# A hand-synchronised DLRM tower: one-hot and gathered embedding lookups, Gram-matrix interactions, and a three-layer MLP over four batch tiles

A Trainium2 kernel in raw Bass, reviewed for correctness before it was run.

## The reference

~~~python
import numpy as np
import jax
import jax.numpy as jnp
def _softmax(x, axis=-1):
    return jax.nn.softmax(x, axis=axis)
def _gelu(x):
    return jax.nn.gelu(x, approximate=True)
def _silu(x):
    return jax.nn.silu(x)
def _sigmoid(x):
    return jax.nn.sigmoid(x)
def _layernorm(x, axis=-1, eps=1e-05):
    m = jnp.mean(x, axis=axis, keepdims=True)
    v = jnp.var(x, axis=axis, keepdims=True)
    return (x - m) / jnp.sqrt(v + eps)
def _scatter_add(tgt, idx, src, axis=0):
    return tgt.at[idx].add(src)
def _segment_sum(src, seg, n):
    return jax.ops.segment_sum(src, seg, n)
kernel_name = 'mk_dlrm_tower_d1_rec_r8_892607'
def setup_inputs(seed: int=0):
    np.random.seed(seed)
    _w = jnp.asarray
    def _rec_inputs():
        import jax
        import jax.numpy as jnp
        _tk = jax.random.key(seed)
        ids = jnp.stack([jax.random.randint(jax.random.fold_in(_tk, 200 + f), (512,), 0, v, jnp.int32) for f, v in enumerate([1000, 1250, 12500, 1250, 12500, 1000, 125000, 1000, 12500, 1250, 12500, 1000, 1250, 1250, 1250, 1250, 1250, 12500, 1000, 1250, 1000, 1250, 1000, 1000, 1000, 1000])], axis=1)
        tbl_0 = 0.05 * jax.random.normal(jax.random.fold_in(_tk, 500 + 0), (1000, 128), jnp.float32)
        tbl_1 = 0.05 * jax.random.normal(jax.random.fold_in(_tk, 500 + 1), (1250, 128), jnp.float32)
        tbl_2 = 0.05 * jax.random.normal(jax.random.fold_in(_tk, 500 + 2), (12500, 128), jnp.float32)
        tbl_3 = 0.05 * jax.random.normal(jax.random.fold_in(_tk, 500 + 3), (1250, 128), jnp.float32)
        tbl_4 = 0.05 * jax.random.normal(jax.random.fold_in(_tk, 500 + 4), (12500, 128), jnp.float32)
        tbl_5 = 0.05 * jax.random.normal(jax.random.fold_in(_tk, 500 + 5), (1000, 128), jnp.float32)
        tbl_6 = 0.05 * jax.random.normal(jax.random.fold_in(_tk, 500 + 6), (125000, 128), jnp.float32)
        tbl_7 = 0.05 * jax.random.normal(jax.random.fold_in(_tk, 500 + 7), (1000, 128), jnp.float32)
        tbl_8 = 0.05 * jax.random.normal(jax.random.fold_in(_tk, 500 + 8), (12500, 128), jnp.float32)
        tbl_9 = 0.05 * jax.random.normal(jax.random.fold_in(_tk, 500 + 9), (1250, 128), jnp.float32)
        tbl_10 = 0.05 * jax.random.normal(jax.random.fold_in(_tk, 500 + 10), (12500, 128), jnp.float32)
        tbl_11 = 0.05 * jax.random.normal(jax.random.fold_in(_tk, 500 + 11), (1000, 128), jnp.float32)
        tbl_12 = 0.05 * jax.random.normal(jax.random.fold_in(_tk, 500 + 12), (1250, 128), jnp.float32)
        tbl_13 = 0.05 * jax.random.normal(jax.random.fold_in(_tk, 500 + 13), (1250, 128), jnp.float32)
        tbl_14 = 0.05 * jax.random.normal(jax.random.fold_in(_tk, 500 + 14), (1250, 128), jnp.float32)
        tbl_15 = 0.05 * jax.random.normal(jax.random.fold_in(_tk, 500 + 15), (1250, 128), jnp.float32)
        tbl_16 = 0.05 * jax.random.normal(jax.random.fold_in(_tk, 500 + 16), (1250, 128), jnp.float32)
        tbl_17 = 0.05 * jax.random.normal(jax.random.fold_in(_tk, 500 + 17), (12500, 128), jnp.float32)
        tbl_18 = 0.05 * jax.random.normal(jax.random.fold_in(_tk, 500 + 18), (1000, 128), jnp.float32)
        tbl_19 = 0.05 * jax.random.normal(jax.random.fold_in(_tk, 500 + 19), (1250, 128), jnp.float32)
        tbl_20 = 0.05 * jax.random.normal(jax.random.fold_in(_tk, 500 + 20), (1000, 128), jnp.float32)
        tbl_21 = 0.05 * jax.random.normal(jax.random.fold_in(_tk, 500 + 21), (1250, 128), jnp.float32)
        tbl_22 = 0.05 * jax.random.normal(jax.random.fold_in(_tk, 500 + 22), (1000, 128), jnp.float32)
        tbl_23 = 0.05 * jax.random.normal(jax.random.fold_in(_tk, 500 + 23), (1000, 128), jnp.float32)
        tbl_24 = 0.05 * jax.random.normal(jax.random.fold_in(_tk, 500 + 24), (1000, 128), jnp.float32)
        tbl_25 = 0.05 * jax.random.normal(jax.random.fold_in(_tk, 500 + 25), (1000, 128), jnp.float32)
        _rk = jax.random.fold_in(_tk, 7)
        r_dense_features = -0.000520686 + 1.00062 * jax.random.normal(jax.random.fold_in(_rk, 101), (512, 128), jnp.float32)
        W_top1 = 0.0405887 * jax.random.normal(jax.random.fold_in(_tk, 801), (607, 512), jnp.float32)
        W_top2 = 0.0441942 * jax.random.normal(jax.random.fold_in(_tk, 802), (512, 256), jnp.float32)
        W_top3 = 0.0625 * jax.random.normal(jax.random.fold_in(_tk, 803), (256, 1), jnp.float32)
        b_top1 = jnp.zeros((512,), jnp.float32)
        b_top2 = jnp.zeros((256,), jnp.float32)
        return (r_dense_features, ids, tbl_0, tbl_1, tbl_2, tbl_3, tbl_4, tbl_5, tbl_6, tbl_7, tbl_8, tbl_9, tbl_10, tbl_11, tbl_12, tbl_13, tbl_14, tbl_15, tbl_16, tbl_17, tbl_18, tbl_19, tbl_20, tbl_21, tbl_22, tbl_23, tbl_24, tbl_25, W_top1, b_top1, W_top2, b_top2, W_top3)
    r_dense_features, ids, tbl_0, tbl_1, tbl_2, tbl_3, tbl_4, tbl_5, tbl_6, tbl_7, tbl_8, tbl_9, tbl_10, tbl_11, tbl_12, tbl_13, tbl_14, tbl_15, tbl_16, tbl_17, tbl_18, tbl_19, tbl_20, tbl_21, tbl_22, tbl_23, tbl_24, tbl_25, W_top1, b_top1, W_top2, b_top2, W_top3 = _rec_inputs()
    def _L0_rec_setup():
        import jax, jax.numpy as jnp
        import numpy as np
        NUM_SPARSE = 26
        EMBED_DIM = 128
        BATCH = 2048
        key = jax.random.key(seed)
        k1, k2 = jax.random.split(key)
        dense_features = jax.random.normal(k1, (BATCH, EMBED_DIM), dtype=jnp.float32)
        sparse_features = jax.random.normal(k2, (BATCH, NUM_SPARSE, EMBED_DIM), dtype=jnp.float32)
        return {'dense_features': dense_features, 'sparse_features': sparse_features}
    _L0_rec_all = _L0_rec_setup()
    _L0_rec_in = {k: v for k, v in _L0_rec_all.items() if k in ()}
    del _L0_rec_all
    return {'r_dense_features': r_dense_features, 'ids': ids, 'tbl_0': tbl_0, 'tbl_1': tbl_1, 'tbl_2': tbl_2, 'tbl_3': tbl_3, 'tbl_4': tbl_4, 'tbl_5': tbl_5, 'tbl_6': tbl_6, 'tbl_7': tbl_7, 'tbl_8': tbl_8, 'tbl_9': tbl_9, 'tbl_10': tbl_10, 'tbl_11': tbl_11, 'tbl_12': tbl_12, 'tbl_13': tbl_13, 'tbl_14': tbl_14, 'tbl_15': tbl_15, 'tbl_16': tbl_16, 'tbl_17': tbl_17, 'tbl_18': tbl_18, 'tbl_19': tbl_19, 'tbl_20': tbl_20, 'tbl_21': tbl_21, 'tbl_22': tbl_22, 'tbl_23': tbl_23, 'tbl_24': tbl_24, 'tbl_25': tbl_25, 'W_top1': W_top1, 'b_top1': b_top1, 'W_top2': W_top2, 'b_top2': b_top2, 'W_top3': W_top3}
def reference(r_dense_features, ids, tbl_0, tbl_1, tbl_2, tbl_3, tbl_4, tbl_5, tbl_6, tbl_7, tbl_8, tbl_9, tbl_10, tbl_11, tbl_12, tbl_13, tbl_14, tbl_15, tbl_16, tbl_17, tbl_18, tbl_19, tbl_20, tbl_21, tbl_22, tbl_23, tbl_24, tbl_25, W_top1, b_top1, W_top2, b_top2, W_top3):
    import jax
    import jax.numpy as jnp
    def _L0_rec_ref(dense_features, sparse_features):
        import jax, jax.numpy as jnp
        import numpy as np
        NUM_SPARSE = 26
        EMBED_DIM = 128
        BATCH = 2048
        F = NUM_SPARSE + 1
        combined = jnp.concatenate([dense_features[:, None, :], sparse_features], axis=1)
        interactions = jnp.einsum('bfd,bgd->bfg', combined, combined)
        iu, ju = jnp.triu_indices(F, k=1)
        interactions_flat = interactions[:, iu, ju]
        return jnp.concatenate([dense_features, interactions_flat], axis=1)
    e = jnp.stack([tbl_0[ids[:, 0]], tbl_1[ids[:, 1]], tbl_2[ids[:, 2]], tbl_3[ids[:, 3]], tbl_4[ids[:, 4]], tbl_5[ids[:, 5]], tbl_6[ids[:, 6]], tbl_7[ids[:, 7]], tbl_8[ids[:, 8]], tbl_9[ids[:, 9]], tbl_10[ids[:, 10]], tbl_11[ids[:, 11]], tbl_12[ids[:, 12]], tbl_13[ids[:, 13]], tbl_14[ids[:, 14]], tbl_15[ids[:, 15]], tbl_16[ids[:, 16]], tbl_17[ids[:, 17]], tbl_18[ids[:, 18]], tbl_19[ids[:, 19]], tbl_20[ids[:, 20]], tbl_21[ids[:, 21]], tbl_22[ids[:, 22]], tbl_23[ids[:, 23]], tbl_24[ids[:, 24]], tbl_25[ids[:, 25]]], axis=1)
    z = _L0_rec_ref(r_dense_features, e)
    z = z.reshape(z.shape[0], -1)
    h = jnp.concatenate([z, r_dense_features], axis=1)
    h = jnp.maximum(h @ W_top1 + b_top1, 0.0)
    h = jnp.maximum(h @ W_top2 + b_top2, 0.0)
    y = h @ W_top3
    return y
_drawn_inputs = setup_inputs
def setup_inputs(seed=0):
    import zlib
    import numpy as np
    out = dict(_drawn_inputs(seed))
    spreads = {'b_top1': (0.0, 0.1), 'b_top2': (0.0, 0.1)}
    factors = {}
    for name, (base, spread) in spreads.items():
        noise = np.random.default_rng([zlib.crc32(name.encode()), seed]).standard_normal(out[name].shape)
        drawn = base * np.exp(spread * noise) if base else spread * noise
        out[name] = jnp.asarray(drawn.astype(out[name].dtype))
    for name, factor in factors.items():
        out[name] = (out[name] * factor).astype(out[name].dtype)
    return out
~~~

## The kernel

A first version; none has passed the check yet.

The kernel computes the whole tower in one pass on raw engine blocks with explicit semaphores. Seven 1000-row tables are looked up by a one-hot matmul on a hi/lo fp32r split, and the other nineteen are fetched by indirect DMA and transposed on the PE. Four samples at a time go through one matmul whose diagonal blocks are their pairwise interactions. These are packed so that layer 1 contracts them against a weight tile that is zero outside the upper triangle. Tiles are software-pipelined over two transpose banks, two MLP banks and a four-bank Gram area.

~~~python
import concourse.bass as bass
from concourse import mybir
from contextlib import ExitStack
fp32 = mybir.dt.float32
fp32r = mybir.dt.float32r
int32 = mybir.dt.int32
ALU = mybir.AluOpType
ACT = mybir.ActivationFunctionType
P = 128
D = 128
TABLES = 26
F = TABLES + 1
TILES = 4
BATCH = TILES * P
ONE_HOT = [18, 20, 22, 23, 24, 25, 0]
ROWS = 1000
CH = 8
RP = ROWS // CH
GATHER = [i for i in range(TABLES) if i not in ONE_HOT]
NG = len(GATHER)
GROUPS = [(2, 1, 4), (6, 1, 4), (10, 1, 4), (14, 1, 4), (18, 2, 3)]
GROUP_AT = [sum(n for _, _, n in GROUPS[:g]) for g in range(len(GROUPS))]
assert [f + s * i for f, s, n in GROUPS for i in range(n)] == [i + 1 for i in GATHER]
Q = 32
SPG = 4
GB = 7
GROUPS_PER_ROUND = 16
ROUNDS = P // (SPG * GROUPS_PER_ROUND)
ROW_BUFS = 3
N1, N2 = 512, 256
C1, C2 = N1 // P, N2 // P
PAIRS = F * (F - 1) // 2
PAIR_LOADS = sum(((f + 1) % GB > 0) + (-(-(f + 1) // GB) < SPG) for f in range(F - 1))
def pair_row(f, g):
    return D + f * F - f * (f + 1) // 2 + g - f - 1
def load_pairs(sp, f, w_pairs, w_top1, loaded):
    k, g0 = divmod(f + 1, GB)
    loads = 0
    if g0:
        n = min(GB, F - GB * k) - g0
        r = pair_row(f, f + 1)
        sp.dma_start(w_pairs[Q * k + f:Q * k + f + 1, g0:g0 + n, :],
                     w_top1[r:r + n, :].rearrange("(o g) n -> o g n", o=1)).then_inc(loaded, 16)
        k += 1
        loads += 1
    if k < SPG:
        r = pair_row(f, GB * k)
        sp.dma_start(w_pairs[Q * k + f:P:Q, :, :],
                     w_top1[r:r + GB * (SPG - k), :].rearrange("(k g) n -> k g n", g=GB)).then_inc(loaded, 16)
        loads += 1
    return loads
def dlrm_tower(nc, A, out):
    ctx = ExitStack()
    with ctx:
        def sb(name, shape, dt=fp32):
            return ctx.enter_context(nc.sbuf_tensor(name, shape, dt))
        def sem(name):
            return ctx.enter_context(nc.semaphore(name))
        ids = sb("ids_i", [P, TILES * TABLES], int32)
        ids_f = sb("ids_f", [P, TILES * TABLES])
        ids_T = sb("ids_T", [TABLES, BATCH], fp32r)
        ident = sb("ident", [P, P])
        ident_r = sb("ident_r", [TABLES, TABLES], fp32r)
        row_of = sb("row_of", [P, CH])
        dense = sb("dense", [P, TILES, D])
        dense_T = sb("dense_T", [D, TILES, P])
        rows = sb("rows", [P, NG, ROW_BUFS, D])
        feat = sb("feat", [D, TILES, P, Q])
        RAWS, SPLITS = 3, 2
        table = sb("table", [RP, RAWS, CH * D])
        table_hi = sb("table_hi", [RP, SPLITS, CH * D], fp32r)
        table_lo = sb("table_lo", [RP, SPLITS, CH * D], fp32r)
        ids_all = sb("ids_all", [P, SPLITS, BATCH])
        one_hot = sb("one_hot", [RP, SPLITS, CH, BATCH], fp32r)
        pairs = sb("pairs", [P, GB, TILES, SPG, P // SPG])
        w_pairs = sb("w_pairs", [P, GB, N1])
        w_dense = sb("w_dense", [P, 2, N1])
        w2 = sb("w2", [P, C1, N2])
        rows8 = sb("rows8", [C1 + 2 * C2, P])
        cols8 = sb("cols8", [P, C1 + 2 * C2])
        h1 = sb("h1", [P, C1, P])
        h2 = sb("h2", [P, C2, P])
        y = sb("y", [1, BATCH])
        ps_gram = ctx.enter_context(nc.psum_tensor("ps_gram", [P, GROUPS_PER_ROUND, P], fp32))
        ps_x = [ctx.enter_context(nc.psum_tensor(f"ps_x{b}", [P, 512], fp32)) for b in range(2)]
        ps_l = [ctx.enter_context(nc.psum_tensor(f"ps_l{b}", [P, 512], fp32)) for b in range(2)]
        s_ids = sem("s_ids")
        s_small = sem("s_small")
        s_dense = sem("s_dense")
        s_w1 = sem("s_w1")
        s_wd = sem("s_wd")
        s_w2 = sem("s_w2")
        s_raw = [sem(f"s_raw{b}") for b in range(RAWS)]
        s_rows = [[sem(f"s_rows{t}_{g}") for g in range(len(GROUPS))] for t in range(TILES)]
        s_out = sem("s_out")
        s_memz = sem("s_memz")
        s_ident = sem("s_ident")
        s_zero = sem("s_zero")
        s_idsf = sem("s_idsf")
        s_idsT = sem("s_idsT")
        s_bc = sem("s_bc")
        s_hi = sem("s_hi")
        s_lo = sem("s_lo")
        s_oh = sem("s_oh")
        s_x = sem("s_x")
        s_xfree = [sem(f"s_xfree{b}") for b in range(2)]
        s_wds = sem("s_wds")
        s_gram = sem("s_gram")
        s_pk_act = sem("s_pk_act")
        s_pk_dve = sem("s_pk_dve")
        s_l = [sem(f"s_l{b}") for b in range(2)]
        s_lfree = [sem(f"s_lfree{b}") for b in range(2)]
        uses = [("dense",)] + [("look", i) for i in range(len(ONE_HOT))]
        uses += [("rows", t, g) for t in range(TILES) for g in range(len(GROUPS))]
        use_of = {u: n for n, u in enumerate(uses)}
        def bank_of(use):
            return use_of[use] % 2
        def wait_bank(eng, use):
            n = use_of[use]
            if n >= 2:
                eng.wait_ge(s_xfree[n % 2], n // 2)
        def wait_feat(eng, t):
            n = use_of[("rows", t, len(GROUPS) - 1)]
            eng.wait_ge(s_xfree[n % 2], n // 2 + 1)
            eng.wait_ge(s_xfree[1 - n % 2], (n + 1) // 2)
        BC = [len(range(b, len(ONE_HOT), 2)) for b in range(2)]
        def l_done(b, t, layer):
            return 1 + t * (3 - b) + layer
        def l_before(b, t, layer):
            return BC[b] + l_done(b, t, layer) - 1
        def feat_fields(t, f, step, n):
            return feat[:, t, :, f:f + step * (n - 1) + 1:step].rearrange("d p f -> d f p")
        block = ctx.enter_context(nc.Block())
        @block.sync
        def _(sp):
            sp.dma_start(ids[:, :], A["ids"].rearrange("(p t) f -> p (t f)", t=TILES)).then_inc(s_ids, 16)
            sp.dma_start(dense[:, :, :], A["r_dense_features"].rearrange("(p t) d -> p t d", t=TILES))\
              .then_inc(s_dense, 16)
            sp.dma_start(rows8[0:C1, :], A["b_top1"].rearrange("(c p) -> c p", p=P)).then_inc(s_small, 16)
            sp.dma_start(rows8[C1:C1 + C2, :], A["b_top2"].rearrange("(c p) -> c p", p=P)).then_inc(s_small, 16)
            sp.dma_start(rows8[C1 + C2:C1 + 2 * C2, :], A["W_top3"].rearrange("(c p) o -> c (p o)", p=P))\
              .then_inc(s_small, 16)
            for i, tb in enumerate(ONE_HOT):
                if i >= RAWS:
                    sp.wait_ge(s_lo, i - RAWS + 1)
                sp.dma_start(table[:, i % RAWS, :], A[f"tbl_{tb}"].rearrange("(p c) d -> p (c d)", c=CH))\
                  .then_inc(s_raw[i % RAWS], 16)
                if i == RAWS - 1:
                    for half, r0 in enumerate((0, D + PAIRS)):
                        sp.dma_start(w_dense[:, half, :], A["W_top1"][r0:r0 + D, :]).then_inc(s_wd, 16)
                    sp.wait_ge(s_zero, 1)
                if i >= RAWS - 1:
                    n = len(ONE_HOT) - RAWS + 1
                    for f in range(i - RAWS + 1, F - 1, n):
                        load_pairs(sp, f, w_pairs, A["W_top1"], s_w1)
            sp.dma_start(w2[:, :, :], A["W_top2"].rearrange("(c p) n -> p c n", p=P)).then_inc(s_w2, 16)
            sp.wait_ge(s_lfree[0], l_before(0, TILES - 1, 3) + 1)
            sp.dma_start(out.rearrange("(a b) c -> a (b c)", a=1), y[:, :]).then_inc(s_out, 16)
            sp.wait_ge(s_out, 16)
        @block.gpsimd
        def _(pool):
            pool.memset(ident[:, :], 0.0).then_inc(s_memz, 1)
            pool.wait_ge(s_memz, 1)
            pool.affine_select(out=ident[:, :], in_=ident[:, :], compare_op=ALU.not_equal, fill=1.0,
                               base=0, pattern=[[-1, P]], channel_multiplier=1).then_inc(s_ident, 1)
            pool.iota(row_of[:, :], pattern=[[1, CH]], base=0, channel_multiplier=CH,
                      allow_small_or_imprecise_dtypes=True).then_inc(s_ident, 1)
            pool.wait_ge(s_ids, 16)
            for t in range(TILES):
                if t >= ROW_BUFS:
                    pool.wait_ge(s_x, use_of[("rows", t - ROW_BUFS, len(GROUPS) - 1)] + 1)
                for g, (_, _, n) in enumerate(GROUPS):
                    for at in range(GROUP_AT[g], GROUP_AT[g] + n):
                        col = t * TABLES + GATHER[at]
                        pool.indirect_dma_start(
                            rows[:, at, t % ROW_BUFS, :], None, A[f"tbl_{GATHER[at]}"],
                            bass.IndirectOffsetOnAxis(ap=ids[:, col:col + 1], axis=0),
                        ).then_inc(s_rows[t][g], 16)
        def evac_rows(eng, copy, t, g):
            f, step, n = GROUPS[g]
            use = ("rows", t, g)
            eng.wait_ge(s_x, use_of[use] + 1)
            src = ps_x[bank_of(use)][:, 0:n * P].rearrange("d (f p) -> d f p", p=P)
            copy(feat_fields(t, f, step, n), src).then_inc(s_xfree[bank_of(use)], 1)
        def pack(eng, copy, t, h, quadrants, done):
            eng.wait_ge(s_gram, ROUNDS * t + h + 1)
            for j in quadrants:
                for k in range(SPG):
                    n = min(GB, F - GB * k)
                    m = GROUPS_PER_ROUND
                    src = ps_gram[Q * j:Q * j + Q, :, F * j + GB * k:F * j + GB * k + n]
                    last = copy(pairs[Q * k:Q * k + Q, 0:n, t, j, m * h:m * h + m],
                                src.rearrange("f m g -> f g m"))
            last.then_inc(done, 1)
        @block.scalar
        def _(act):
            def copy(dst, src):
                return act.activation(dst, src, ACT.Copy)
            act.wait_ge(s_ident, 1)
            copy(ident_r[:, :], ident[0:TABLES, 0:TABLES]).then_inc(s_idsT, 1)
            act.wait_ge(s_l[0], 1)
            copy(cols8[:, :], ps_l[0][:, 0:C1 + 2 * C2]).then_inc(s_lfree[0], 1)
            act.wait_ge(s_l[1], 1)
            copy(ids_T[:, :], ps_l[1][0:TABLES, :]).then_inc(s_lfree[1], 1)
            def ids_out(i):
                act.wait_ge(s_bc, i + 1)
                if i >= SPLITS:
                    act.wait_ge(s_oh, CH * (i - SPLITS + 1))
                copy(ids_all[:, i % SPLITS, :], ps_l[i % 2][:, :]).then_inc(s_lfree[i % 2], 1)
            def split_hi(i):
                act.wait_ge(s_raw[i % RAWS], 16 * (i // RAWS + 1))
                if i >= SPLITS:
                    act.wait_ge(s_x, use_of[("look", i - SPLITS)] + 1)
                copy(table_hi[:, i % SPLITS, :], table[:, i % RAWS, :]).then_inc(s_hi, 1)
            def looked_out(i):
                use = ("look", i)
                act.wait_ge(s_x, use_of[use] + 1)
                dst = feat[:, :, :, ONE_HOT[i] + 1]
                copy(dst, ps_x[bank_of(use)][:, :].rearrange("d (t p) -> d t p", t=TILES))\
                    .then_inc(s_xfree[bank_of(use)], 1)
            ids_out(0)
            split_hi(0)
            ids_out(1)
            split_hi(1)
            for i in range(len(ONE_HOT)):
                if i + 2 < len(ONE_HOT):
                    ids_out(i + 2)
                looked_out(i)
                if i + 2 < len(ONE_HOT):
                    split_hi(i + 2)
            for g in range(1, len(GROUPS), 2):
                evac_rows(act, copy, 0, g)
            act.wait_ge(s_lfree[0], 1)
            for t in range(TILES):
                nxt = t + 1 < TILES
                pack(act, copy, t, 0, (2, 3), s_pk_act)
                if nxt:
                    evac_rows(act, copy, t + 1, 1)
                pack(act, copy, t, 1, (2, 3), s_pk_act)
                act.wait_ge(s_l[1], l_done(1, t, 1))
                for c in range(2):
                    last = act.activation(h1[:, 2 + c, :], ps_l[1][:, c * P:c * P + P], ACT.Relu,
                                          bias=cols8[:, 2 + c:3 + c])
                last.then_inc(s_lfree[1], 1)
                act.wait_ge(s_l[1], l_done(1, t, 2))
                act.activation(h2[:, 1, :], ps_l[1][:, 0:P], ACT.Relu,
                               bias=cols8[:, C1 + 1:C1 + 2]).then_inc(s_lfree[1], 1)
                if nxt:
                    evac_rows(act, copy, t + 1, 3)
        @block.vector
        def _(dve):
            def copy(dst, src):
                return dve.tensor_copy(dst, src)
            dve.memset(w_pairs[:, :, :], 0.0).then_inc(s_zero, 1)
            dve.wait_ge(s_ids, 16)
            copy(ids_f[:, :], ids[:, :]).then_inc(s_idsf, 1)
            dve.wait_ge(s_x, use_of[("dense",)] + 1)
            src = ps_x[0][:, :].rearrange("d (t p) -> d t p", t=TILES)
            for t in range(TILES):
                copy(dense_T[:, t, :].rearrange("d (j m) -> d j m", j=SPG),
                     src[:, t, :].rearrange("d (m j) -> d j m", j=SPG))
            copy(feat[:, :, :, 0], src)\
                .then_inc(s_xfree[0], 1)
            for i in range(len(ONE_HOT)):
                b = i % SPLITS
                dve.wait_ge(s_hi, i + 1)
                if i >= SPLITS:
                    dve.wait_ge(s_x, use_of[("look", i - SPLITS)] + 1)
                dve.tensor_tensor(table_lo[:, b, :], table[:, i % RAWS, :], table_hi[:, b, :].bitcast(fp32),
                                  ALU.subtract).then_inc(s_lo, 1)
                if i == 0:
                    dve.wait_ge(s_ident, 2)
                dve.wait_ge(s_lfree[i % 2], i // 2 + 2)
                for c in range(CH):
                    dve.tensor_scalar(one_hot[:, b, c, :], ids_all[0:RP, b, :], row_of[0:RP, c:c + 1], None,
                                      ALU.is_equal).then_inc(s_oh, 1)
                if i == 0:
                    dve.memset(feat[:, :, :, F:Q], 0.0).then_inc(s_zero, 1)
                if i == 1:
                    dve.wait_ge(s_wd, 32)
                    dve.tensor_tensor(w_dense[:, 0, :], w_dense[:, 0, :], w_dense[:, 1, :], ALU.add)\
                       .then_inc(s_wds, 1)
            for g in range(0, len(GROUPS), 2):
                evac_rows(dve, copy, 0, g)
            dve.wait_ge(s_lfree[0], 1)
            def relu(dst, src, bias):
                return dve.tensor_scalar(dst, src, bias, 0.0, ALU.add, ALU.max)
            for t in range(TILES):
                nxt = t + 1 < TILES
                pack(dve, copy, t, 0, (0, 1), s_pk_dve)
                if nxt:
                    evac_rows(dve, copy, t + 1, 0)
                pack(dve, copy, t, 1, (0, 1), s_pk_dve)
                if nxt:
                    evac_rows(dve, copy, t + 1, 2)
                dve.wait_ge(s_l[0], l_done(0, t, 1))
                for c in range(2):
                    last = relu(h1[:, c, :], ps_l[0][:, c * P:c * P + P], cols8[:, c:c + 1])
                last.then_inc(s_lfree[0], 1)
                dve.wait_ge(s_l[0], l_done(0, t, 2))
                relu(h2[:, 0, :], ps_l[0][:, 0:P], cols8[:, C1:C1 + 1]).then_inc(s_lfree[0], 1)
                dve.wait_ge(s_l[0], l_done(0, t, 3))
                dst = y[:, :].rearrange("o (m j t) -> o t j m", j=SPG, t=TILES)[:, t, :, :]
                copy(dst, ps_l[0][0:1, 0:P].rearrange("o (j m) -> o j m", j=SPG)).then_inc(s_lfree[0], 1)
                if nxt:
                    evac_rows(dve, copy, t + 1, 4)
        @block.tensor
        def _(pe):
            pe.wait_ge(s_ident, 1)
            pe.wait_ge(s_dense, 16)
            for t in range(TILES):
                last = pe.transpose(ps_x[0][:, t * P:t * P + P], dense[:, t, :], ident[:, :])
            last.then_inc(s_x, 1)
            pe.wait_ge(s_idsf, 1)
            for t in range(TILES):
                last = pe.transpose(ps_l[1][0:TABLES, t * P:t * P + P],
                                    ids_f[:, t * TABLES:t * TABLES + TABLES], ident[:, :])
            last.then_inc(s_l[1], 1)
            pe.wait_ge(s_small, 48)
            pe.transpose(ps_l[0][:, 0:C1 + 2 * C2], rows8[:, :], ident[0:C1 + 2 * C2, 0:C1 + 2 * C2])\
              .then_inc(s_l[0], 1)
            def broadcast_ids(i):
                if i == 0:
                    pe.wait_ge(s_idsT, 1)
                    pe.wait_ge(s_lfree[1], 1)
                pe.wait_ge(s_lfree[i % 2], i // 2 + 1)
                tb = ONE_HOT[i]
                pe.matmul(ps_l[i % 2][:, :], ident_r[:, tb:tb + 1].to_broadcast([TABLES, P]), ids_T[:, :],
                          start=True, stop=True).then_inc(s_bc, 1)
            def lookup(i):
                b = i % SPLITS
                use = ("look", i)
                wait_bank(pe, use)
                pe.wait_ge(s_lo, i + 1)
                for c in range(CH):
                    pe.wait_ge(s_oh, CH * i + c + 1)
                    for part in (table_hi, table_lo):
                        last = pe.matmul(ps_x[bank_of(use)][:, :], part[:, b, c * D:c * D + D],
                                         one_hot[:, b, c, :], start=(c == 0 and part is table_hi),
                                         stop=(c == CH - 1 and part is table_lo))
                last.then_inc(s_x, 1)
            def transpose_rows(t, g):
                use = ("rows", t, g)
                wait_bank(pe, use)
                pe.wait_ge(s_rows[t][g], 16 * GROUPS[g][2])
                for n in range(GROUPS[g][2]):
                    last = pe.transpose(ps_x[bank_of(use)][:, n * P:n * P + P],
                                        rows[:, GROUP_AT[g] + n, t % ROW_BUFS, :], ident[:, :])
                last.then_inc(s_x, 1)
            def grams(t, h):
                r = ROUNDS * t + h
                if h == 0:
                    wait_feat(pe, t)
                if r >= 1:
                    pe.wait_ge(s_pk_act, r)
                    pe.wait_ge(s_pk_dve, r)
                for m in range(GROUPS_PER_ROUND):
                    at = (h * GROUPS_PER_ROUND + m) * SPG
                    samples = feat[:, t, at:at + SPG, :]
                    last = pe.matmul(ps_gram[:, m, 0:SPG * F], samples.rearrange("d s f -> d (s f)"),
                                     samples[:, :, 0:F], start=True, stop=True)
                last.then_inc(s_gram, 1)
            def layer1(t):
                if t == 0:
                    pe.wait_ge(s_wds, 1)
                    pe.wait_ge(s_w1, 16 * PAIR_LOADS)
                pe.wait_ge(s_pk_act, ROUNDS * (t + 1))
                pe.wait_ge(s_pk_dve, ROUNDS * (t + 1))
                for c in range(C1):
                    b = c // 2
                    if c % 2 == 0:
                        pe.wait_ge(s_lfree[b], l_before(b, t, 1))
                    o = ps_l[b][:, (c % 2) * P:(c % 2) * P + P]
                    pe.matmul(o, w_dense[:, 0, c * P:c * P + P], dense_T[:, t, :], start=True, stop=False)
                    for g in range(GB):
                        kp = P if GB * (SPG - 1) + g < F else P - Q
                        last = pe.matmul(o, w_pairs[0:kp, g, c * P:c * P + P],
                                         pairs[0:kp, g, t, :, :].rearrange("p j m -> p (j m)"),
                                         start=False, stop=(g == GB - 1))
                    if c % 2:
                        last.then_inc(s_l[b], 1)
            def layer2(t):
                if t == 0:
                    pe.wait_ge(s_w2, 16)
                pe.wait_ge(s_lfree[0], l_before(0, t, 2))
                pe.wait_ge(s_lfree[1], l_before(1, t, 2))
                for m in range(C2):
                    for c in range(C1):
                        last = pe.matmul(ps_l[m][:, 0:P], w2[:, c, m * P:m * P + P], h1[:, c, :],
                                         start=(c == 0), stop=(c == C1 - 1))
                    last.then_inc(s_l[m], 1)
            def layer3(t):
                pe.wait_ge(s_lfree[0], l_before(0, t, 3))
                pe.wait_ge(s_lfree[1], l_before(1, t, 3))
                for m in range(C2):
                    last = pe.matmul(ps_l[0][0:1, 0:P], cols8[:, C1 + C2 + m:C1 + C2 + m + 1],
                                     h2[:, m, :], start=(m == 0), stop=(m == C2 - 1))
                last.then_inc(s_l[0], 1)
            broadcast_ids(0)
            broadcast_ids(1)
            for i in range(len(ONE_HOT)):
                if i + 2 < len(ONE_HOT):
                    broadcast_ids(i + 2)
                lookup(i)
            for g in range(len(GROUPS)):
                transpose_rows(0, g)
            pe.wait_ge(s_zero, 2)
            for t in range(TILES):
                nxt = t + 1 < TILES
                grams(t, 0)
                if nxt:
                    transpose_rows(t + 1, 0)
                    transpose_rows(t + 1, 1)
                grams(t, 1)
                if nxt:
                    transpose_rows(t + 1, 2)
                layer1(t)
                layer2(t)
                layer3(t)
                if nxt:
                    transpose_rows(t + 1, 3)
                    transpose_rows(t + 1, 4)
_IN = (["r_dense_features", "ids"] + [f"tbl_{i}" for i in range(TABLES)]
       + ["W_top1", "b_top1", "W_top2", "b_top2", "W_top3"])
def kernel(**inputs):
    import numpy as _np
    import concourse.bacc as _bacc
    from concourse import mybir as _mybir
    from concourse.bass_utils import run_bass_kernel_spmd as _run
    nc = _bacc.Bacc("TRN2", target_bir_lowering=False, num_devices=1)
    arrays, args = {}, {}
    for name in _IN:
        a = _np.ascontiguousarray(inputs[name])
        arrays[f"in_{name}_dram"] = a
        args[name] = nc.dram_tensor(f"in_{name}_dram", a.shape, _mybir.dt.from_np(a.dtype),
                                    kind="ExternalInput").ap()
    out = nc.dram_tensor("out_0_dram", (BATCH, 1), _mybir.dt.float32, kind="ExternalOutput").ap()
    dlrm_tower(nc, args, out)
    r = _run(nc, [arrays], core_ids=[0])
    return r.results[0]["out_0_dram"]
~~~

## The check

The check is the build for the chip, then a run in the instruction-level simulator with its race detector on. The run must end, and the outputs must be finite and agree with the reference within bounds. The ways it can end:

A. it passes
B. a data race: two accesses to the same memory (SBUF, PSUM or DRAM) that nothing orders, a PSUM bank conflict among them
C. a semaphore race: a wait that different increments can meet, or an increment or clear that is not ordered with a wait and can change what the wait sees
D. deadlock or hang: instructions wait on each other for ever, whether the build finds the cycle, the simulator stops, or the run times out
E. NaN or inf turns up in an output or on the way
F. wrong values: finite, but they differ from the reference by more than the check allows
G. a read of memory that was never written or still holds another tile's data, or an access out of bounds
H. the build refuses the kernel: no space, an operand or instruction that the hardware rules do not allow, or a check of the builder such as low-precision accumulation
I. the chip stops the program with an error

## The review, before the run

**ps_x banks.** There are 28 uses: dense is 0, lookups are 1 to 7, and rows(t,g) is 8+5t+g.
- Use n waits `s_xfree[n % 2] >= n // 2`, which is exactly the number of earlier uses of that bank. PE order keeps later uses from filling the count, even though ACT and DVE both increment it.
- `wait_feat` for t=0 has n=12. It asks 7 on bank 0 (0,2,…,12) and 6 on bank 1 (1,3,…,11), which is right. Odd n (t=1, n=17) gives 9 and 9, also right.

**ps_l banks.** After start-up `s_lfree` is 1+4=5 and 1+3=4.
- `l_before(0,0,1)`=5 and `l_before(1,0,1)`=4. Layer 2 asks 6 and 5, layer 3 asks 7 and 6, and the next tile asks 8 and 6. All match the evacuations.
- The output DMA waits for 17, and 5+12=17.
- `s_l` is 1+3t+layer and 1+2t+layer. Broadcasts use `s_bc`, so they do not disturb it.

**Lookup ring.**
- Raw slots are refilled after `s_lo >= i-2`, and `s_lo` follows ACT's read through `s_hi`.
- `table_hi`, `table_lo` and `one_hot` slots wait for `s_x` of lookup i-2. `ids_all` waits for `s_oh`.
- ACT's `ids_out(i+2)` needs one-hot i and broadcast i+2. The PE issues that broadcast before lookup i, so there is no cycle.

**Tile loop order.** Each transpose needs only an evacuation placed earlier in the DVE or ACT stream. For example, (t+1,2) needs DVE's (t+1,0), which comes straight after `pack(t,0)`. No deadlock found.

**Gathers.** Each group has its own semaphore and waits for its full 16·n. Slot 0 is reused at t=3 after `s_x >= 13`, when rows(0,4) has been transposed.

**Gram area.**
- Round r waits for r packs on each engine, and layer 1 waits for 2(t+1).
- ACT and DVE read the same four banks at once, but ACT takes partitions 64–127 and DVE 0–63. The PSUM page of the Trainium skill puts collisions at bank × 32-partition quadrant, so this split is legal. It depends on the detector using that granularity.
- Each group of four outputs in a bank uses `start=True` with no later accumulation, so cleared bits do no harm.

**Weights.**
- `pair_row` agrees with the reference's upper-triangle order. There are 23+21=44 loads and the wait is 16·44.
- Loads follow the memset through `s_zero >= 1` and touch disjoint elements.
- The second load brings one extra row into quadrant 3, g=6. That row, and the unwritten `pairs` there, are skipped by `kp = P - Q`.

**Initialised data.** `feat` fields 0, 1, 2–18, 19–26 and 27–31 are all written, and `s_zero >= 2` guards the padding. The unused Gram columns 108–127 are never read.

**Layout.** Sample 4p+t with p=4m+j is consistent through `dense_T`, `pairs` and the `(m j t)` output order.

**Same-engine hazards.** Pool's in-place `affine_select` waits on `s_memz`, and ACT waits on `s_lfree[0]` before using `cols8` as bias. `h1` and `h2` rewrites are ordered through later PE layers.

**Numerics.** One-hot ids are below 1000, so they should survive fp32r. The hi/lo split recovers most of fp32. Everything else is fp32.

**Space.** PSUM is 4+2+2 = 8 banks. SBUF adds up to about 210,430 bytes per partition, against roughly 208 KiB (212,992) usable on trn2 by the skill's SBUF page. It fits with about 2.5 KiB to spare.

**Least trusted.** The builder-facing forms come first: the step-0 fp32r stationary `ident_r[:, tb:tb+1].to_broadcast([TABLES, P])` with 26 rows, the 3-D moving operand `samples[:, :, 0:F]` against a flat 108-column output, and the DMA destination `w_pairs[Q * k + f:P:Q, :, :]` stepping 32 partitions in dim 0. Each looks legal: dim 0 carries the partitions and the element counts agree. The concurrent reads of `ps_gram` come second.

Chances: A 64%, B 10%, C 3%, D 3%, E 1%, F 5%, G 2%, H 11%, I 1%.

Forecast: A

## The result

The version passed the check.

## Why

One passing run is the evidence. The orderings below are read from the code, and the slips named are not run.

**Transpose banks.** The 28 uses of `ps_x` alternate between two banks, and both ACT and DVE increment `s_xfree`. A count from two engines could be filled by the wrong evacuation. It is not, because `eng.wait_ge(s_xfree[n % 2], n // 2)` asks for every earlier use of that bank. The PE cannot start use n, whose evacuation would give the next increment, until they are all in. One count lower would let the PE overwrite a bank still being read.

**MLP banks.** Start-up leaves `s_lfree` at 5 and 4: one copy each, plus four and three broadcasts. `BC` carries that asymmetry, and `l_before` yields 5 and 4 for tile 0's layer 1. After start-up only DVE increments bank 0 and only ACT bank 1. The output DMA waits for 17, which is 5 plus three for each of four tiles. With `BC[1]` as 4, the PE would wait for 5 on bank 1 where only 4 can arrive before tile 0's layer 1, and it would hang.

**Unwritten quarter.** `pack` writes `0:n`, with n = 6 for k = 3. So `pairs[96:128, 6]` is never written, and each of the 21 second loads leaves one extra row of `W_top1` in the matching weights. The line `kp = P if GB * (SPG - 1) + g < F else P - Q` gives 96 rows for g = 6 and skips both. Contracting all 128 rows would be a read of memory that was never written, which the check does not allow.

**Triangle and padding.** `w_pairs` is zeroed first, and `sp.wait_ge(s_zero, 1)` holds back all 44 pair loads. The lower triangle and rows 27 to 31 of each quadrant therefore stay zero. The Gram rows for fields 27 to 31 come from `dve.memset(feat[:, :, :, F:Q], 0.0)`, and `pe.wait_ge(s_zero, 2)` precedes every Gram matmul.

**Gram reads.** DVE packs quadrants 0 and 1 while ACT packs 2 and 3 of the same banks. A new round waits for both counts, `s_pk_act` and `s_pk_dve`, to reach r. The run raised no bank conflict for this split.

**DMA counts.** Where several loads share a semaphore, the waiter asks for the total: 48 on `s_small`, 32 on `s_wd`, 16·44 on `s_w1`, and 16·n per gather group. A raw-table slot has its own semaphore and is refilled only after `s_lo` shows the previous contents consumed. A wait below the total could be met by a mix of unfinished transfers.

**Pool's shared semaphore.** `s_ident` is incremented by `affine_select` and then by `iota`. The waits for 1 mean the identity only because the two complete in order on Pool. DVE, which needs `row_of`, waits for 2.

**Numerics.** `table_lo` is the table minus its rounded `table_hi`, and both parts accumulate in one PSUM group. The result met the bounds.

**Not settled.** The run does not show the error margin, how much the low part contributes, or how many bits fp32r keeps. It also does not show at what granularity the detector judges bank conflicts, beyond accepting this one.

## On a chip

A chip run is not shown. The concurrent `ps_gram` reads rest on the Trainium skill's PSUM page, which reports different quadrants of one bank running clean on trn2. Whether fp32r on the chip rounds as in the simulator rests on nothing shown.

## The review in hindsight

The forecast was right. The deciding step was counting the shared semaphores with real numbers: 5 and 4 after start-up, 17 at the output, and 7 and 6 in `wait_feat` for t = 0. With its `n // 2` count for `ps_x`, that covered the semaphores that two engines increment, `s_xfree` and `s_lfree[0]`. The review also found the unwritten quarter of `pairs` and tied it to `kp = P - Q`.

There is one real gap. It did not examine `s_ident`, which two Pool instructions increment while ACT and the PE wait for only 1. The wait means the identity only if `affine_select` completes before `iota`, and that deserved a line.

Its doubts about the broadcast stationary operand, the 3-D moving operand and the stepped-partition DMA destination were answered by the build and the run. Its 11% on H was a fair price for forms that the code alone could not confirm.

## What to carry to other kernels

When two engines increment one semaphore, number every use of the buffer, check that each wait that guards a reuse of the buffer asks for all earlier uses, and check that no later use whose increment could stand in for a missing one can add it before that wait is met. Include the start-up increments, since they can differ between banks that later look symmetric. Where padding rounds a contraction up, find the rows nobody writes and check that the operand slice leaves them out. When several DMAs that can be in flight together share one semaphore, wait for the full total.
